# A change to a kernel

A Trainium2 kernel in raw Bass. Each change is traced through the code before it is run; then its result is given, and at the end why.

## The inputs

The reference program's inputs, by name, type and shape:

~~~text
x: float32 [64, 128, 512]
ctx_2048: float32 [64, 128, 512]
mask_BxS2_bk0: bool [64, 128]
L0_ffn_G: float32 [512, 8]
L0_ffn_gate_w: float32 [8, 64, 512]
L0_ffn_up_w: float32 [8, 64, 512]
L0_ffn_down_w: float32 [8, 512, 64]
L0_ffn_lora_A: float32 [8, 16, 512]
L0_ffn_lora_B: float32 [8, 512, 16]
~~~

## The kernel

This version passes the check below. Parts that the changes do not touch are left out, as marked.

~~~python
from contextlib import ExitStack
import numpy as np
import concourse.bass as bass
from concourse import mybir
F32 = mybir.dt.float32
F32R = mybir.dt.float32r
BF16 = mybir.dt.bfloat16
I32 = mybir.dt.int32
U32 = mybir.dt.uint32
U8 = mybir.dt.uint8
ALU = mybir.AluOpType
ACT = mybir.ActivationFunctionType
AX = mybir.AxisListType
B, S, D = 64, 128, 512
P = 128
KD = D // P
E, FE, R = 8, 64, 16
TOK = B * S
EPS = 1e-5
BIG = 1e30
SCALE = 1.0 / np.sqrt(float(D))
# ... lines 22 to 28 stand in the diff
SINKS = 2 * E - 1
# ... lines 30 to 42 stand in the diff
        def sb_of(held, name, shape, dt=F32):
            return held.enter_context(nc.sbuf_tensor(name, [P] + shape, dt))
        def sb(name, shape, dt=F32):
            return sb_of(stack, name, shape, dt)
        def sem(name):
# ... lines 48 to 88 stand in the diff
            place = sb_of(sweep, "place", [TB, 2, E])
        xb, hb = sb("xb", [RI, XW]), sb("hb", [RH, D])
        hT = sb("hT", [2, KD, P])
        th, gg = sb("th", [2, FE]), sb("gg", [2, KG])
        ggT_hi, ggT_lo = sb("ggT_hi", [2, P], F32R), sb("ggT_lo", [2, P], F32R)
        x1_rows = [nc.dram_tensor(f"x1_rows{k}", (ROWS, XW), F32).ap() for k in range(2)]
        x_loaded = [sem(f"x_loaded{i}") for i in range(RX)]
        cc_loaded = [sem(f"cc_loaded{i}") for i in range(RC)]
        const_loaded, g_loaded, wg_loaded, dn_loaded, dn_hi_ready, dn_lo_ready = map(
            sem, ("const_loaded", "g_loaded", "wg_loaded", "dn_loaded", "dn_hi_ready", "dn_lo_ready"))
        mask_loaded = sem("mask_loaded")
        set_up, pad_set, before_ready = sem("set_up"), sem("pad_set"), sem("before_ready")
        st1_done, mv1_ready, rstd1_step, xn_ready = map(sem, ("st1_done", "mv1_ready", "rstd1_step", "xn_ready"))
        xT_done, xnT_ready, scores_done = map(sem, ("xT_done", "xnT_ready", "scores_done"))
# ... lines 103 to 113 stand in the diff
        padded = [sem(f"padded{k}") for k in range(2)]
        sinks_set = sem("sinks_set")
        x1_loaded = [sem(f"x1_loaded{i}") for i in range(RI)]
        out_stored = [sem(f"out_stored{i}") for i in range(RI)]
        h_ready, hT_done, hT_ready, gu_done, th_ready, t1_ready, gg_ready, ggT_done, hi_ready, lo_ready, y_done, z_ready = map(
            sem, ("h_ready", "hT_done", "hT_ready", "gu_done", "th_ready", "t1_ready", "gg_ready", "ggT_done", "hi_ready", "lo_ready",
                  "y_done", "z_ready"))
        def left(q, ring):
            return 16 * (q // ring)
        def all_left(n, slot, ring):
# ... lines 124 to 130 stand in the diff
            return t - stage if 0 <= t - stage < 2 * NQ else None
        block = stack.enter_context(nc.Block())
        @block.sync
        def _(sp):
            def load_x(n):
                if n >= RX:
                    sp.wait_ge(x1_ready, n - RX + 1)
                sp.dma_start(x_sb[:, n % RX, :], x[n]).then_inc(x_loaded[n % RX], 16)
# ... lines 139 to 145 stand in the diff
            load_cc(0)
            load_x(3)
# ... lines 148 to 158 left out
            for n in range(5, B):
                if n + 6 < B:
# ... lines 161 to 167 left out
            def pad_x1(e):
                at = sp.value_load(fill_i[0:1, e:e + 1], min_val=0, max_val=NOWHERE - P)
                sp.dma_start(x1_rows[0][bass.ds(at, P), :], pad[:]).then_inc(padded[0], 16)
            def set_sink(i):
                at = sp.value_load(fill_i[0:1, E + i:E + i + 1], min_val=0, max_val=NOWHERE - P) if i < E else NOWHERE + (i - E) * P
# ... lines 173 to 201 left out
            for i in range(RI):
                sp.wait_ge(out_stored[i], all_left(2 * NQ, i, RI))
        @block.tensor
        def _(pe):
            def turn_x(n):
                pe.wait_ge(xn_ready, n + 1)
                if n >= 1:
                    pe.wait_ge(xnT_ready, n)
# ... lines 210 to 270 stand in the diff
                if in_sweep(t, 2):
# ... lines 272 to 290 stand in the diff
                if q >= 2:
                    pe.wait_ge(hT_ready, q - 1)
                for k in range(KD):
                    mm = pe.transpose(hT_ps[q % 2][:, k * P:(k + 1) * P], hb[:, q % RH, k * P:(k + 1) * P], ident)
                mm.then_inc(hT_done, 1)
            def expert_at(q):
                k, at = divmod(q, NQ)
                return pe.value_load(table_i[0:1, k, at:at + 1], min_val=0, max_val=(E - 1) * WE)
            def gate_up(q, at):
# ... lines 300 to 302 left out
                for k in range(KD):
                    mm = pe.matmul(gu_ps[q % 2][:, 0:GU], hT[:, q % 2, k, :], wg_flat[:, bass.ds(at + k * GU, GU)], start=(k == 0), stop=(k == KD - 1))
# ... lines 305 to 334 left out
        def _(act):
            def keep_xT(n):
                act.wait_ge(xT_done, n + 1)
                if n >= 2:
                    act.wait_ge(scores_done, n - 1)
                act.copy(xnT[:, n % 2, :, :], xT_ps[:].rearrange("p (k s) -> p k s", k=KD)).then_inc(xnT_ready, 1)
            def keep_pT(n):
                act.wait_ge(pT_done, n + 1)
# ... lines 343 to 359 stand in the diff
                if n >= 2:
                    act.wait_ge(xT_done, n - 1)
                act.activation(xn[:, n % 2, :], x_sb[:, n % RX, :], ACT.Identity, scale=rstd1[:, m % 2, b:b + 1],
                               bias=shift1[:, m % 2, b:b + 1]).then_inc(xn_ready, 1)
            def down_hi(e):
                if e == 0:
                    act.wait_ge(dn_loaded, 16)
                act.copy(dn_hi[0:KG, e, 0:D], dn_raw[0:KG, e, :]).then_inc(dn_hi_ready, 1)
            def softmax_exp(n):
                act.wait_ge(masked_ready, n + 1)
                if n >= 2:
                    act.wait_ge(pT_done, n - 1)
                    act.wait_ge(rinv_ready, n - 1)
# ... lines 373 to 379 stand in the diff
            act.dma_start(g_sb[:], g).then_inc(g_loaded, 16)
# ... lines 381 to 389 stand in the diff
                if in_sweep(t, 1):
# ... lines 391 to 404 stand in the diff
                act.wait_ge(pad_set, 2)
                act.wait_ge(fill_ready, 1)
                for e in range(E // 2):
                    at = act.value_load(fill_i[0:1, e:e + 1], min_val=0, max_val=NOWHERE - P)
                    act.dma_start(x1_rows[0][bass.ds(at, P), :], pad[:]).then_inc(padded[0], 16)
            pad_x1()
            def normalise(q):
# ... lines 412 to 415 left out
                act.activation(hb[:, q % RH, :], xb[:, i, 0:D], ACT.Identity, scale=xb[:, i, RSTD:RSTD + 1],
                               bias=xb[:, i, SHIFT:SHIFT + 1]).then_inc(h_ready, 1)
# ... lines 418 to 445 left out
        def _(dve):
            def stats_x(n):
                m, b = divmod(n, TB)
                dve.wait_ge(x_loaded[n % RX], 16 * (n // RX + 1))
                if n >= 2:
                    dve.wait_ge(mv1_ready, n - 1)
                dve.bn_stats(st1[:, n % 2, :], x_sb[:, n % RX, :]).then_inc(st1_done, 1)
                if m >= 2:
                    dve.wait_ge(rstd1_step, norms_done(n - 2 * TB))
                dve.wait_ge(st1_done, n + 1)
                dve.bn_aggr(mv1[:, m % 2, b, :], st1[:, n % 2, :]).then_inc(mv1_ready, 1)
            def mask_rows():
                dve.wait_ge(mask_loaded, 16)
                dve.tensor_reduce(any_sb[0:B, :], mask_sb[0:B, :], AX.X, ALU.max).then_inc(any_ready, 1)
# ... lines 460 to 466 stand in the diff
                    dve.wait_ge(prob_ready, n - 1)
                dve.tensor_tensor_reduce(masked[:, n % 2, :], sc_ps[:, 0:S], zeros[:], -SCALE, 3e38, ALU.add, ALU.min,
                                         rowmin[:, n % 2, :]).then_inc(masked_ready, 1)
            def row_weights(n):
                dve.wait_ge(prob_ready, n + 1)
                if n >= 2:
                    dve.wait_ge(x1_ready, n - 1)
                dve.reciprocal(rinv[:, n % 2, :], rowsum[:, n % 2, :]).then_inc(rinv_ready, 1)
            def add_readout(n):
                m, b = divmod(n, TB)
                dve.wait_ge(rinv_ready, n + 1)
                dve.wait_ge(readout_done, n + 1)
                if n >= RE and b == 0:
# ... lines 480 to 486 stand in the diff
                if n >= 2:
                    dve.wait_ge(mv2_ready, n - 1)
# ... lines 489 to 497 stand in the diff
            def slots_of(m):
# ... lines 499 to 516 stand in the diff
                dve.tensor_tensor(hot[:, m % 2, 0:TB, :].rearrange("p b (k e) -> p b k e", k=2),
# ... lines 518 to 552 stand in the diff
                if in_sweep(t, -5):
# ... lines 554 to 612 stand in the diff
                if q >= 2:
                    dve.wait_ge(gg_ready, q - 1)
                dve.scalar_tensor_tensor(out=t1[:, j, 0:FE], in0=th[:, j, :], scalar=1.0, in1=gu_ps[j][:, 0:FE],
                                         op0=ALU.add, op1=ALU.mult).then_inc(t1_ready, 1)
# ... lines 617 to 619 left out
                dve.tensor_tensor(gg[:, j, :], t1[:, j, :], gu_ps[j][:, FE:GU], ALU.mult).then_inc(gg_ready, 1)
            def gated_lo(q):
# ... lines 622 to 624 left out
                dve.tensor_tensor(ggT_lo[0:KG, q % 2, :], gT_ps[0:KG, 0:P], ggT_hi[0:KG, q % 2, :].bitcast(F32), ALU.subtract).then_inc(lo_ready, 1)
            def weigh_expert(q):
                row = xb[:, q % RI, :]
# ... lines 628 to 644 left out
        def _(pool):
            def norms_x(i):
                lo, hi = norm_groups[i]
                m, b = divmod(lo, TB)
# ... lines 649 to 677 stand in the diff
            def scatter_x1(n, k):
# ... lines 679 to 685 stand in the diff
                row = xb[:, q % RI, :]
                pool.wait_ge(z_ready, q + 1)
                if q < NQ:
                    pool.indirect_dma_start(out=out[:, :], out_offset=rows_at(row, TOKEN), in_=row[:, 0:D], in_offset=None,
                                            bounds_check=TOK - 1, oob_is_err=False).then_inc(out_stored[q % RI], 16)
                else:
# ... lines 692 to 697 stand in the diff
            pool.wait_ge(set_up, 1)
            norms_x(0)
            pool.wait_ge(pad_set, 1)
            pool.wait_ge(const_loaded, 16)
            pool.tensor_scalar(pad[:, TOKEN:TOKEN + 1].bitcast(I32), const_sb[:, PART:PART + 1], float(TOK), None, ALU.add)
# ... lines 703 to 719 stand in the diff
                if q == NQ:
# ... lines 721 to 724 left out
def kernel(x, ctx_2048, mask_BxS2_bk0, L0_ffn_G, L0_ffn_gate_w, L0_ffn_up_w, L0_ffn_down_w, L0_ffn_lora_A, L0_ffn_lora_B):
    import concourse.bacc as bacc
# ... lines 727 to 746 stand in the diff
    consts[:, SINK:SINK + SINKS] = np.arange(P)[:, None] + P * np.arange(SINKS)
    consts[:, IDS:IDS + TB] = np.arange(P)[:, None] + P * np.arange(TB)
    arrays = {"x": x, "cc": cc, "mask": mask, "wg": into, "dn": back, "g": g, "consts": consts}
    arrays = {f"in_{n}": np.ascontiguousarray(a) for n, a in arrays.items()}
    nc = bacc.Bacc("TRN2", target_bir_lowering=False, num_devices=1)
    args = [nc.dram_tensor(n, a.shape, mybir.dt.from_np(a.dtype), kind="ExternalInput").ap() for n, a in arrays.items()]
    args.append(nc.dram_tensor("out_x", (TOK + SINKS * P, D), F32, kind="ExternalOutput").ap())
    xattn_moe(nc, *args)
    return run_bass_kernel_spmd(nc, [arrays], core_ids=[0]).results[0]["out_x"][:TOK].reshape(B, S, D)
~~~

## The check

Each version is built for the chip and then run in the instruction-level simulator with its race detector on. The run must end, and the outputs must be finite and agree with the reference within bounds. A version can fail by a data race, a semaphore race, a deadlock, NaN or inf, wrong values, a read of memory that it has not written, or a refusal by the build. The simulator fills memory that was never written with NaN and refuses most reads of bytes that still belong to an earlier tile.

## Change 1, to the kernel above

~~~diff
--- before.py
+++ after.py
@@ -22,7 +22,7 @@
 TB = 4
 NB = B // TB
 REGION = TOK + 2 * P
-NOWHERE = E // 2 * REGION
+NOWHERE = E * REGION
 ROWS = NOWHERE + (E - 1) * P
 XW, SHIFT, RSTD, W1, ROW1, W2, ROW2, TOKEN = 520, 512, 513, 514, 515, 516, 517, 518
 NQ = TOK // P + E - 1
@@ -30,13 +30,15 @@
 GU = 2 * FE + R
 KG = FE + R
 WE = KD * GU
-SWEEP = B + 11
+SWEEP = B + 8
 TICKS = 2 * NQ + 3
 RX, RC, RE = 11, 5, 16
+CG, CT = D, D + E
+CW = CT + KD * (S + E)
 RI, RH = 16, 3
 F = E + 1
-IDENT, BEFORE, BASE, SIGN, BLOCK0, STEP, IOTA, UPTO, PART, IDS, SINK = np.cumsum(
-    [0, P, P, E, E, F, F, E, F * F, 1, TB]).tolist()
+IDENT, BEFORE, BASE, BLOCK0, IOTA, UPTO, PART, IDS, SINK = np.cumsum(
+    [0, P, P, 2 * E, F, E, F * F, 1, TB]).tolist()
 NCONST = SINK + SINKS
 def xattn_moe(nc, x, cc, mask, wg, dn, g, consts, out):
     with ExitStack() as stack:
@@ -48,41 +50,44 @@
             return stack.enter_context(nc.semaphore(name))
         def bank(name):
             return stack.enter_context(nc.psum_tensor(name, [P, 512], F32))
-        banks = [bank(f"bank{i}") for i in range(8)]
-        xT_ps, sc_ps, pT_ps, h2T_ps = banks[0], banks[1], banks[2], banks[5]
-        rd_ps, rt_ps = banks[3:5], banks[6:8]
-        hT_ps, gu_ps, gT_ps, y_ps = banks[0:2], banks[2:4], banks[4], banks[5:7]
+        bank0, bank1, bank2, bank3 = (bank(f"bank{i}") for i in range(4))
+        rd_ps = [stack.enter_context(nc.psum_tensor(f"rd{i}", [P, 1024], F32)) for i in range(2)]
+        RD, RG = 256, 768
+        xT_ps, sc_ps, pT_ps, rt_ps = bank0, bank1, bank2, bank3
+        PROD, TOTAL = 128, 256
+        hT_ps, gu_ps, gT_ps, y_ps = (bank0, bank1), (bank2, bank3), rd_ps[0][:, 0:512], (rd_ps[1][:, 0:512], rd_ps[1][:, 512:1024])
         wg_sb = sb("wg_sb", [E, WE])
         dn_hi, dn_lo = sb("dn_hi", [E, WE], F32R), sb("dn_lo", [E, WE], F32R)
         wg_flat, hi_flat, lo_flat = (w[:].rearrange("p e f -> p (e f)") for w in (wg_sb, dn_hi, dn_lo))
-        g_sb = sb("g_sb", [KD, E])
+        g_sb, g_mean, avg = sb("g_sb", [KD, E]), sb("g_mean", [E]), sb("avg", [P])
         const_sb = sb("const_sb", [NCONST])
         ident = const_sb[:, IDENT:IDENT + P]
         before, ones, tile_of = sb("before", [P], BF16), sb("ones", [P], BF16), sb("tile_of", [B], BF16)
+        base = sb("base", [2 * E], BF16)
         nhalf4 = sb("nhalf4", [TB])
         pad, zeros = sb("pad", [XW]), sb("zeros", [S])
         t1 = sb("t1", [2, KG])
         counts, blocks = sb("counts", [2, E], I32), sb("blocks", [2, F], I32)
         ends2, ends, past = sb("ends2", [2, F, F]), sb("ends", [2, F]), sb("past", [2, E])
-        fill, begins, first_row = sb("fill", [2, E]), sb("begins", [2, F]), sb("first_row", [2, F])
+        begins, first_row = sb("begins", [2, F]), sb("first_row", [2, F])
         jump, jumps = sb("jump", [2, E]), sb("jumps", [2])
         expert, table = sb("expert", [2]), sb("table", [4])
         table_i, fill_i, sink_i = sb("table_i", [4, P], I32), sb("fill_i", [2 * E], I32), sb("sink_i", [SINKS, 2], I32)
         with ExitStack() as sweep:
             dn_raw = sb_of(sweep, "dn_raw", [E, D])
             x_sb = sb_of(sweep, "x_sb", [RX, D])
-            cc_sb = sb_of(sweep, "cc_sb", [RC, 2, D])
+            cc_sb = sb_of(sweep, "cc_sb", [RC, CW])
             mask_sb, any_sb = sb_of(sweep, "mask_sb", [S], U8), sb_of(sweep, "any_sb", [1])
-            bias, valid = sb_of(sweep, "bias", [S], BF16), sb_of(sweep, "valid", [B])
+            bias, valid = sb_of(sweep, "bias", [S + E], BF16), sb_of(sweep, "valid", [B])
             st1, mv1, var1, rstd1 = sb_of(sweep, "st1", [2, 6]), sb_of(sweep, "mv1", [2, TB, 2]), sb_of(sweep, "var1", [TB]), sb_of(sweep, "rstd1", [2, TB])
             neg1, shift1 = sb_of(sweep, "neg1", [TB]), sb_of(sweep, "shift1", [2, TB])
+            std1, xg, lg = sb_of(sweep, "std1", [2, TB]), sb_of(sweep, "xg", [2, E]), sb_of(sweep, "lg", [2, TB, E])
             xn, xnT = sb_of(sweep, "xn", [2, D]), sb_of(sweep, "xnT", [2, KD, P])
             masked, rowmin = sb_of(sweep, "masked", [2, S]), sb_of(sweep, "rowmin", [2, 1])
             prob, rowsum, rinv = sb_of(sweep, "prob", [2, S]), sb_of(sweep, "rowsum", [2, 1]), sb_of(sweep, "rinv", [2, 1])
             pT = sb_of(sweep, "pT", [2, S])
             xe = sb_of(sweep, "xe", [RE, XW])
             st2 = sb_of(sweep, "st2", [2, 6])
-            h2, h2T = sb_of(sweep, "h2", [2, D]), sb_of(sweep, "h2T", [2, KD, P])
             top, which = sb_of(sweep, "top", [TB, E]), sb_of(sweep, "which", [TB, E], U32)
             lexp, lsum, linv = sb_of(sweep, "lexp", [TB, E]), sb_of(sweep, "lsum", [TB]), sb_of(sweep, "linv", [TB])
             hot = sb_of(sweep, "hot", [2, TB + 1, 2 * E], BF16)
@@ -103,11 +108,12 @@
         any_ready, valid_done, valid_ready, bias_ready = map(sem, ("any_ready", "valid_done", "valid_ready", "bias_ready"))
         masked_ready, prob_ready, rinv_ready = map(sem, ("masked_ready", "prob_ready", "rinv_ready"))
         pT_done, pT_ready, readout_done, x1_ready = map(sem, ("pT_done", "pT_ready", "readout_done", "x1_ready"))
-        st2_done, mv2_ready, eps_added, rstd2_step, h2_ready = map(sem, ("st2_done", "mv2_ready", "eps_added", "rstd2_step", "h2_ready"))
-        h2T_done, h2T_ready, logits_done = map(sem, ("h2T_done", "h2T_ready", "logits_done"))
-        top_ready, which_ready, gap_ready, lexp_ready, hot_ready = map(sem, ("top_ready", "which_ready", "gap_ready", "lexp_ready", "hot_ready"))
-        lsum_ready, linv_ready, count_done, signed_ready, place_step, row_ready, seen_ready, token_ready = map(
-            sem, ("lsum_ready", "linv_ready", "count_done", "signed_ready", "place_step", "row_ready", "seen_ready", "token_ready"))
+        st2_done, mv2_ready, rstd2_step = map(sem, ("st2_done", "mv2_ready", "rstd2_step"))
+        avg_set, mean_done, mean_ready, g_centred = map(sem, ("avg_set", "mean_done", "mean_ready", "g_centred"))
+        prod_done, prod_ready, part_ready, logit_ready = map(sem, ("prod_done", "prod_ready", "part_ready", "logit_ready"))
+        top_ready, which_ready, gap_step, lexp_ready, hot_ready = map(sem, ("top_ready", "which_ready", "gap_step", "lexp_ready", "hot_ready"))
+        lsum_ready, linv_ready, count_done, place_ready, row_ready, seen_ready, token_ready, weight_ready = map(
+            sem, ("lsum_ready", "linv_ready", "count_done", "place_ready", "row_ready", "seen_ready", "token_ready", "weight_ready"))
         x1_scattered = [[sem(f"x1_scattered{k}_{i}") for i in range(RE // TB)] for k in range(2)]
         total_done, tab_step, table_ready, tabT_done, tabT_ready, fill_ready = map(
             sem, ("total_done", "tab_step", "table_ready", "tabT_done", "tabT_ready", "fill_ready"))
@@ -124,7 +130,7 @@
             return 16 * len(range(slot, n, ring))
         norm_groups = [(0, 1), (1, TB)] + [(n, n + TB) for n in range(TB, B, TB)]
         def norms_done(n):
-            return 4 * next(i + 1 for i, (lo, hi) in enumerate(norm_groups) if n < hi)
+            return 5 * next(i + 1 for i, (lo, hi) in enumerate(norm_groups) if n < hi)
         def in_sweep(t, stage):
             return 0 <= t - stage < B
         def in_tick(t, stage):
@@ -139,7 +145,7 @@
             def load_cc(n):
                 if n >= RC:
                     sp.wait_ge(readout_done, n - RC + 1)
-                sp.dma_start(cc_sb[:, n % RC, :, :], cc[n]).then_inc(cc_loaded[n % RC], 16)
+                sp.dma_start(cc_sb[:, n % RC, :], cc[n]).then_inc(cc_loaded[n % RC], 16)
             load_x(0)
             load_x(1)
             load_x(2)
@@ -210,61 +216,66 @@
                 for k in range(KD):
                     mm = pe.transpose(xT_ps[:, k * P:(k + 1) * P], xn[:, n % 2, k * P:(k + 1) * P], ident)
                 mm.then_inc(xT_done, 1)
+            def by_feature(n, k, width):
+                at = CT + k * (S + E)
+                return cc_sb[:, n % RC, at:at + width]
             def scores(n):
                 pe.wait_ge(xnT_ready, n + 1)
                 pe.wait_ge(cc_loaded[n % RC], 16 * (n // RC + 1))
                 if n >= 1:
                     pe.wait_ge(masked_ready, n)
+                    pe.wait_ge(part_ready, n)
                 else:
                     pe.wait_ge(bias_ready, 2)
                     pe.wait_ge(before_ready, 1)
-                pe.matmul(sc_ps[:, 0:S], tile_of[:, n:n + 1].broadcast_to([P, S]), bias[:], start=True, stop=False)
+                pe.matmul(sc_ps[:, 0:S + E], tile_of[:, n:n + 1].broadcast_to([P, S]), bias[:], start=True, stop=False)
                 for k in range(KD):
-                    mm = pe.matmul(sc_ps[:, 0:S], xnT[:, n % 2, k, :], cc_sb[:, n % RC, 1, k * S:(k + 1) * S], start=False, stop=(k == KD - 1))
+                    mm = pe.matmul(sc_ps[:, 0:S + E], xnT[:, n % 2, k, :], by_feature(n, k, S + E), start=False, stop=(k == KD - 1))
                 mm.then_inc(scores_done, 1)
+            def context_by_g(n):
+                pe.wait_ge(cc_loaded[n % RC], 16 * (n // RC + 1))
+                if n == 0:
+                    pe.wait_ge(g_centred, 1)
+                if n >= 1:
+                    pe.wait_ge(pT_ready, n)
+                for k in range(KD):
+                    mm = pe.matmul(pT_ps[:, PROD:PROD + E], by_feature(n, k, S), g_sb[:, k, :], start=(k == 0), stop=(k == KD - 1))
+                mm.then_inc(prod_done, 1)
             def turn_prob(n):
                 pe.wait_ge(prob_ready, n + 1)
-                if n >= 1:
-                    pe.wait_ge(pT_ready, n)
+                pe.wait_ge(prod_ready, n + 1)
                 pe.transpose(pT_ps[:, 0:S], prob[:, n % 2, :], ident).then_inc(pT_done, 1)
             def readout(n):
                 pe.wait_ge(pT_ready, n + 1)
-                if n >= 2:
+                pe.wait_ge(prod_ready, n + 1)
+                if n >= 2:
+                    pe.wait_ge(logit_ready, n - 1)
                     pe.wait_ge(x1_ready, n - 1)
-                pe.matmul(rd_ps[n % 2][:], pT[:, n % 2, :], cc_sb[:, n % RC, 0, :], start=True, stop=True).then_inc(readout_done, 1)
-            def turn_h2(n):
-                pe.wait_ge(h2_ready, n + 1)
-                if n >= 1:
-                    pe.wait_ge(h2T_ready, n)
-                for k in range(KD):
-                    mm = pe.transpose(h2T_ps[:, k * P:(k + 1) * P], h2[:, n % 2, k * P:(k + 1) * P], ident)
-                mm.then_inc(h2T_done, 1)
-            def logits(n):
-                m, b = divmod(n, TB)
-                pe.wait_ge(h2T_ready, n + 1)
-                if n == 0:
-                    pe.wait_ge(g_loaded, 16)
-                    pe.wait_ge(valid_ready, 1)
-                if b == 0 and m >= 2:
-                    pe.wait_ge(signed_ready, m - 1)
-                for k in range(KD):
-                    mm = pe.matmul(rt_ps[m % 2][:, b * E:(b + 1) * E], h2T[:, n % 2, k, :], g_sb[:, k, :], start=(k == 0), stop=(k == KD - 1))
-                mm.then_inc(logits_done, 1)
+                pe.matmul(rd_ps[n % 2][:, RD:512], pT[:, n % 2, :], cc_sb[:, n % RC, 0:512 - RD], start=True, stop=True)
+                pe.matmul(rd_ps[n % 2][:, 512:RG + E], pT[:, n % 2, :], cc_sb[:, n % RC, 512 - RD:CT], start=True, stop=True).then_inc(readout_done, 1)
             def rank(m):
                 i, width = m % 2, 2 * E
-                counted = rt_ps[i][:, 64:64 + TB * width]
+                counted = rt_ps[:, 0:TB * width]
                 pe.wait_ge(hot_ready, m + 1)
                 pe.wait_ge(seen_ready, m + 1)
                 if m == 0:
-                    pe.wait_ge(before_ready, 2)
+                    pe.wait_ge(before_ready, 3)
+                if m >= 1:
+                    pe.wait_ge(place_ready, m)
                 chosen = hot[:, i, 0:TB, :].rearrange("p b f -> p (b f)")
-                pe.matmul(counted, before[:], chosen, start=True, stop=False)
+                pe.matmul(counted, ones[:], base[:].rearrange("p (b f) -> p b f", b=1).broadcast_to([P, TB, width]), start=True, stop=False)
+                pe.matmul(counted, before[:], chosen, start=False, stop=False)
                 for back in range(1, TB):
                     pe.matmul(counted[:, back * width:], ones[:], chosen[:, 0:(TB - back) * width], start=False, stop=False)
                 pe.matmul(counted, ones[:], hot[:, i, TB:TB + 1, :].broadcast_to([P, TB, width]), start=False, stop=True).then_inc(count_done, 1)
             pe.wait_ge(const_loaded, 16)
             pe.wait_ge(any_ready, 1)
-            pe.matmul(rt_ps[0][:, 0:B], any_sb[0:B, :].broadcast_to([B, P]), ident[0:B, 0:B], start=True, stop=True).then_inc(valid_done, 1)
+            pe.matmul(rt_ps[:, 0:B], any_sb[0:B, :].broadcast_to([B, P]), ident[0:B, 0:B], start=True, stop=True).then_inc(valid_done, 1)
+            pe.wait_ge(avg_set, 1)
+            pe.wait_ge(g_loaded, 16)
+            for k in range(KD):
+                mm = pe.matmul(pT_ps[:, PROD:PROD + E], avg[:], g_sb[:, k, :], start=(k == 0), stop=(k == KD - 1))
+            mm.then_inc(mean_done, 1)
             for t in range(SWEEP):
                 if in_sweep(t, 1):
                     scores(t - 1)
@@ -272,19 +283,17 @@
                     turn_prob(t - 2)
                 if in_sweep(t, 0):
                     turn_x(t)
-                if in_sweep(t, 5):
-                    logits(t - 5)
-                if in_sweep(t, 10) and (t - 10) % TB == 0:
-                    rank((t - 10) // TB)
+                if in_sweep(t, 1):
+                    context_by_g(t - 1)
                 if in_sweep(t, 2):
                     readout(t - 2)
-                if in_sweep(t, 4):
-                    turn_h2(t - 4)
+                if in_sweep(t, 6) and (t - 6) % TB == 0:
+                    rank((t - 6) // TB)
             pe.wait_ge(seen_ready, NB + 1)
-            pe.matmul(rt_ps[NB % 2][:, 0:2 * E], ones[:], hot[:, NB % 2, TB, :], start=True, stop=True).then_inc(total_done, 1)
+            pe.matmul(pT_ps[:, TOTAL:TOTAL + 2 * E], ones[:], hot[:, NB % 2, TB, :], start=True, stop=True).then_inc(total_done, 1)
             pe.wait_ge(table_ready, 1)
             for k in range(4):
-                mm = pe.matmul(rt_ps[1][0:1, k * P:(k + 1) * P], table[:, k:k + 1], ident, start=True, stop=True)
+                mm = pe.matmul(bank0[0:1, k * P:(k + 1) * P], table[:, k:k + 1], ident, start=True, stop=True)
             mm.then_inc(tabT_done, 1)
             def turn_h(q):
                 pe.wait_ge(h_ready, q + 1)
@@ -343,17 +352,15 @@
                 if n >= 2:
                     act.wait_ge(readout_done, n - 1)
                 act.activation(pT[:, n % 2, :], pT_ps[:, 0:S], ACT.Copy, scale=valid[:, n:n + 1]).then_inc(pT_ready, 1)
-            def keep_h2T(n):
-                act.wait_ge(h2T_done, n + 1)
-                if n >= 2:
-                    act.wait_ge(logits_done, n - 1)
-                act.copy(h2T[:, n % 2, :, :], h2T_ps[:].rearrange("p (k s) -> p k s", k=KD)).then_inc(h2T_ready, 1)
-            def normalise_x1(n):
-                act.wait_ge(rstd2_step, 2 * n + 2)
-                if n >= 2:
-                    act.wait_ge(h2T_done, n - 1)
-                act.activation(h2[:, n % 2, :], xe[:, n % RE, 0:D], ACT.Identity, scale=xe[:, n % RE, RSTD:RSTD + 1],
-                               bias=xe[:, n % RE, SHIFT:SHIFT + 1]).then_inc(h2_ready, 1)
+            def keep_part(n):
+                m, b = divmod(n, TB)
+                act.wait_ge(masked_ready, n + 1)
+                if n >= 2:
+                    act.wait_ge(logit_ready, n - 1)
+                act.activation(xg[:, n % 2, :], sc_ps[:, S:S + E], ACT.Copy, scale=std1[:, m % 2, b:b + 1]).then_inc(part_ready, 1)
+            def keep_prod(n):
+                act.wait_ge(prod_done, n + 1)
+                act.copy(cc_sb[:, n % RC, CG:CT], pT_ps[:, PROD:PROD + E]).then_inc(prod_ready, 1)
             def normalise_x(n):
                 m, b = divmod(n, TB)
                 act.wait_ge(rstd1_step, norms_done(n))
@@ -373,7 +380,7 @@
                 act.activation(prob[:, n % 2, :], masked[:, n % 2, :], ACT.Exp, scale=-1.0, bias=rowmin[:, n % 2, :],
                                accum_out=rowsum[:, n % 2, :]).then_inc(prob_ready, 1)
             def router_exp(m):
-                act.wait_ge(gap_ready, m + 1)
+                act.wait_ge(gap_step, 2 * m + 2)
                 act.activation(lexp[:], lexp[:], ACT.Exp).then_inc(lexp_ready, 1)
             act.dma_start(mask_sb[0:B, :], mask).then_inc(mask_loaded, 16)
             act.dma_start(const_sb[:], consts).then_inc(const_loaded, 16)
@@ -381,9 +388,11 @@
             act.wait_ge(const_loaded, 16)
             act.copy(tile_of[:], ident[:, 0:B]).then_inc(before_ready, 1)
             act.copy(before[:], const_sb[:, BEFORE:BEFORE + P]).then_inc(before_ready, 1)
+            act.copy(base[:], const_sb[:, BASE:BASE + 2 * E]).then_inc(before_ready, 1)
             normalise_x(0)
             act.wait_ge(valid_done, 1)
-            act.copy(valid[:], rt_ps[0][:, 0:B]).then_inc(valid_ready, 1)
+            act.copy(valid[:], rt_ps[:, 0:B]).then_inc(valid_ready, 1)
+            act.wait_ge(valid_ready, 1)
             for t in range(SWEEP):
                 if in_sweep(t, 2):
                     keep_pT(t - 2)
@@ -391,14 +400,14 @@
                     softmax_exp(t - 1)
                 if in_sweep(t, 0):
                     keep_xT(t)
-                if in_sweep(t, 9) and (t - 9) % TB == 0:
-                    router_exp((t - 9) // TB)
-                if in_sweep(t, 3):
-                    normalise_x1(t - 3)
+                if in_sweep(t, 1):
+                    keep_part(t - 1)
+                if in_sweep(t, 7) and (t - 7) % TB == 0:
+                    router_exp((t - 7) // TB)
+                if in_sweep(t, 1):
+                    keep_prod(t - 1)
                 if in_sweep(t, -1):
                     normalise_x(t + 1)
-                if in_sweep(t, 4):
-                    keep_h2T(t - 4)
                 if t % 4 == 1 and t // 4 - 4 in range(E):
                     down_hi(t // 4 - 4)
             def pad_x1():
@@ -460,7 +469,7 @@
                 dve.memset(bias[:], 0.0).then_inc(bias_ready, 1)
                 dve.wait_ge(any_ready, 1)
                 dve.wait_ge(bias_ready, 1)
-                dve.tensor_scalar(bias[0:B, :], mask_sb[0:B, :], any_sb[0:B, :], BIG, ALU.subtract, ALU.mult).then_inc(bias_ready, 1)
+                dve.tensor_scalar(bias[0:B, 0:S], mask_sb[0:B, :], any_sb[0:B, :], BIG, ALU.subtract, ALU.mult).then_inc(bias_ready, 1)
             def mask_scores(n):
                 dve.wait_ge(scores_done, n + 1)
                 if n >= 2:
@@ -480,7 +489,7 @@
                     slots = RE // TB
                     dve.wait_ge(x1_scattered[0][m % slots], 16 * TB * (m // slots))
                     dve.wait_ge(x1_scattered[1][m % slots], 16 * TB * (m // slots))
-                dve.scalar_tensor_tensor(out=xe[:, n % RE, 0:D], in0=rd_ps[n % 2][:], scalar=rinv[:, n % 2, :], in1=x_sb[:, n % RX, :],
+                dve.scalar_tensor_tensor(out=xe[:, n % RE, 0:D], in0=rd_ps[n % 2][:, RD:RG], scalar=rinv[:, n % 2, :], in1=x_sb[:, n % RX, :],
                                          op0=ALU.mult, op1=ALU.add).then_inc(x1_ready, 1)
             def stats_x1(n):
                 dve.wait_ge(x1_ready, n + 1)
@@ -489,9 +498,15 @@
                 dve.bn_stats(st2[:, n % 2, :], xe[:, n % RE, 0:D]).then_inc(st2_done, 1)
                 dve.wait_ge(st2_done, n + 1)
                 dve.bn_aggr(xe[:, n % RE, SHIFT:RSTD + 1], st2[:, n % 2, :]).then_inc(mv2_ready, 1)
-                dve.wait_ge(mv2_ready, n + 1)
-                var = xe[:, n % RE, RSTD:RSTD + 1]
-                dve.tensor_scalar(var, var, EPS, None, ALU.add).then_inc(eps_added, 1)
+            def add_logits(n):
+                m, b = divmod(n, TB)
+                dve.wait_ge(part_ready, n + 1)
+                dve.wait_ge(readout_done, n + 1)
+                dve.wait_ge(rinv_ready, n + 1)
+                if m >= 2 and b == 0:
+                    dve.wait_ge(which_ready, m - 1)
+                dve.scalar_tensor_tensor(out=lg[:, m % 2, b, :], in0=rd_ps[n % 2][:, RG:RG + E], scalar=rinv[:, n % 2, :], in1=xg[:, n % 2, :],
+                                         op0=ALU.mult, op1=ALU.add).then_inc(logit_ready, 1)
             def down_lo(e):
                 dve.wait_ge(dn_hi_ready, e + 1)
                 dve.tensor_tensor(dn_lo[0:KG, e, 0:D], dn_raw[0:KG, e, :], dn_hi[0:KG, e, 0:D].bitcast(F32), ALU.subtract).then_inc(dn_lo_ready, 1)
@@ -499,18 +514,17 @@
                 at = TB * m % RE
                 return slice(at, at + TB)
             def pick(m):
-                ps = rt_ps[m % 2]
-                dve.wait_ge(logits_done, TB * m + TB)
+                dve.wait_ge(logit_ready, TB * m + TB)
                 if m >= 1:
-                    dve.wait_ge(lexp_ready, m)
+                    dve.wait_ge(gap_step, 2 * m)
                 for b in range(TB):
-                    op = dve.max(top[:, b, :], ps[:, b * E:(b + 1) * E])
+                    op = dve.max(top[:, b, :], lg[:, m % 2, b, :])
                 op.then_inc(top_ready, 1)
                 dve.wait_ge(top_ready, m + 1)
                 if m >= 1:
                     dve.wait_ge(hot_ready, m)
                 for b in range(TB):
-                    op = dve.max_index(which[:, b, :], top[:, b, :], ps[:, b * E:(b + 1) * E])
+                    op = dve.max_index(which[:, b, :], top[:, b, :], lg[:, m % 2, b, :])
                 op.then_inc(which_ready, 1)
             def choose(m):
                 dve.wait_ge(which_ready, m + 1)
@@ -518,35 +532,49 @@
                                   which[:, :, 0:2].rearrange("p b (k o) -> p b k o", o=1).broadcast_to([P, TB, 2, E]),
                                   const_sb[:, IOTA:IOTA + E].rearrange("p (b k e) -> p b k e", b=1, k=1).broadcast_to([P, TB, 2, E]),
                                   ALU.is_equal).then_inc(hot_ready, 1)
-                dve.tensor_tensor(lexp[:], top[:], top[:, :, 0:1].broadcast_to([P, TB, E]), ALU.subtract).then_inc(gap_ready, 1)
+            def gaps(m):
+                if m >= 1:
+                    dve.wait_ge(lsum_ready, m)
+                dve.tensor_tensor(lexp[:], top[:], top[:, :, 0:1].broadcast_to([P, TB, E]), ALU.subtract).then_inc(gap_step, 1)
+                dve.wait_ge(gap_step, 2 * m + 1)
+                dve.wait_ge(rstd2_step, 2 * m + 2)
+                dve.tensor_tensor(lexp[:], lexp[:], xe[:, slots_of(m), RSTD:RSTD + 1].broadcast_to([P, TB, E]), ALU.mult).then_inc(gap_step, 1)
             def seen(m):
                 dve.wait_ge(hot_ready, m + 1)
                 with nc.allow_low_precision(reason="counts of at most B tokens are exact in bf16"):
                     dve.tensor_reduce(hot[:, 1 - m % 2, TB, :], hot[:, m % 2, :, :].rearrange("p b f -> p f b"), AX.X, ALU.add).then_inc(seen_ready, 1)
+            def locate(m):
+                counted = rt_ps[:, 0:TB * 2 * E]
+                dve.wait_ge(count_done, m + 1)
+                dve.wait_ge(hot_ready, m + 1)
+                if m >= 1:
+                    dve.wait_ge(row_ready, m)
+                dve.tensor_tensor(place[:].rearrange("p b k e -> p (b k e)"), counted, hot[:, m % 2, 0:TB, :].rearrange("p b f -> p (b f)"),
+                                  ALU.mult).then_inc(place_ready, 1)
+                dve.wait_ge(place_ready, m + 1)
+                with nc.allow_low_precision(reason="one row number and zeros, exact in float32"):
+                    dve.tensor_reduce(xe[:, slots_of(m), ROW1:ROW2 + 1:2].bitcast(I32), place[:], AX.X, ALU.add).then_inc(row_ready, 1)
             def weigh(m):
+                own = slots_of(m)
                 dve.wait_ge(lexp_ready, m + 1)
                 dve.tensor_reduce(lsum[:], lexp[:], AX.X, ALU.add).then_inc(lsum_ready, 1)
+                dve.scalar_tensor_tensor(out=xe[:, own, SHIFT], in0=xe[:, own, SHIFT], scalar=-1.0, in1=xe[:, own, RSTD], op0=ALU.mult, op1=ALU.mult)
                 dve.wait_ge(lsum_ready, m + 1)
                 dve.reciprocal(linv[:], lsum[:]).then_inc(linv_ready, 1)
                 dve.wait_ge(linv_ready, m + 1)
-                dve.scalar_tensor_tensor(out=xe[:, slots_of(m), W1:W2 + 1:2], in0=lexp[:, :, 0:2], scalar=0.5,
+                dve.scalar_tensor_tensor(out=xe[:, own, W1:W2 + 1:2], in0=lexp[:, :, 0:2], scalar=0.5,
                                          in1=linv[:].rearrange("p (b o) -> p b o", o=1).broadcast_to([P, TB, 2]),
-                                         op0=ALU.mult, op1=ALU.mult)
-            def locate(m):
-                ps = rt_ps[m % 2][:, 64:64 + 2 * E * TB].rearrange("p (b k e) -> p (b k) e", b=TB, k=2)
-                sign = const_sb[:, SIGN:SIGN + E].rearrange("p (b e) -> p b e", b=1).broadcast_to([P, 2 * TB, E])
-                dve.wait_ge(count_done, m + 1)
-                if m >= 1:
-                    dve.wait_ge(row_ready, m)
-                dve.tensor_tensor(place[:].rearrange("p b k e -> p (b k) e"), ps, sign, ALU.mult).then_inc(signed_ready, 1)
-            def find_rows(m):
-                dve.wait_ge(place_step, 2 * m + 2)
-                with nc.allow_low_precision(reason="one row number and zeros, exact in float32"):
-                    dve.tensor_reduce(xe[:, slots_of(m), ROW1:ROW2 + 1:2].bitcast(I32), place[:], AX.X, ALU.add).then_inc(row_ready, 1)
+                                         op0=ALU.mult, op1=ALU.mult).then_inc(weight_ready, 1)
+            def centre_g():
+                dve.wait_ge(mean_done, 1)
+                dve.tensor_copy(g_mean[:], pT_ps[:, PROD:PROD + E]).then_inc(mean_ready, 1)
+                dve.wait_ge(mean_ready, 1)
+                dve.tensor_tensor(g_sb[:], g_sb[:], g_mean[:].rearrange("p (k e) -> p k e", k=1).broadcast_to([P, KD, E]), ALU.subtract).then_inc(g_centred, 1)
             dve.memset(hot[:, 0, TB, :], 0.0).then_inc(seen_ready, 1)
             dve.memset(zeros[:], 0.0)
             stats_x(0)
             mask_rows()
+            centre_g()
             for n in range(1, 5):
                 stats_x(n)
             for t in range(SWEEP):
@@ -554,59 +582,58 @@
                     stats_x(t + 5)
                 if in_sweep(t, 1):
                     mask_scores(t - 1)
-                if in_sweep(t, 9) and (t - 9) % TB == 0:
-                    pick((t - 9) // TB)
-                    choose((t - 9) // TB)
-                    seen((t - 9) // TB)
-                if in_sweep(t, 10) and (t - 10) % TB == 0:
-                    locate((t - 10) // TB)
-                    weigh((t - 10) // TB)
-                if in_sweep(t, 11) and (t - 11) % TB == 0:
-                    find_rows((t - 11) // TB)
+                if in_sweep(t, 6) and (t - 6) % TB == 0:
+                    pick((t - 6) // TB)
+                    choose((t - 6) // TB)
+                    seen((t - 6) // TB)
+                if in_sweep(t, 7) and (t - 7) % TB == 0:
+                    gaps((t - 7) // TB)
+                    locate((t - 7) // TB)
                 if t % 4 == 2 and t // 4 - 4 in range(E):
                     down_lo(t // 4 - 4)
                 if in_sweep(t, 2):
                     row_weights(t - 2)
+                    add_logits(t - 2)
                     add_readout(t - 2)
                     stats_x1(t - 2)
+                if in_sweep(t, 7) and (t - 7) % TB == 0:
+                    weigh((t - 7) // TB)
             def of_expert(at, n=E):
                 return const_sb[:, at:at + n].rearrange("p (k e) -> p k e", k=1).broadcast_to([P, 2, n])
-            total = rt_ps[NB % 2][:, 0:2 * E].rearrange("p (k e) -> p k e", k=2)
+            total = pT_ps[:, TOTAL:TOTAL + 2 * E].rearrange("p (k e) -> p k e", k=2)
             upto = const_sb[:, UPTO:UPTO + F * F].rearrange("p (k e f) -> p k e f", k=1, e=F).broadcast_to([P, 2, F, F])
             q_here = const_sb[:, PART:PART + 1]
             dve.memset(blocks[:, :, E], 0)
             dve.wait_ge(total_done, 1)
             dve.tensor_scalar(counts[:], total, float(P - 1), None, ALU.add).then_inc(tab_step, 1)
-            dve.tensor_tensor(fill[:], total, of_expert(SIGN), ALU.mult).then_inc(tab_step, 1)
+            dve.tensor_tensor(fill_i[:].rearrange("p (k e) -> p k e", k=2), total, of_expert(BLOCK0), ALU.add).then_inc(fill_ready, 1)
             dve.wait_ge(tab_step, 1)
             dve.tensor_scalar(blocks[:, :, 0:E], counts[:], 7, None, ALU.logical_shift_right).then_inc(tab_step, 1)
             dve.wait_ge(tab_step, 2)
-            dve.tensor_tensor(fill_i[:].rearrange("p (k e) -> p k e", k=2), fill[:], of_expert(BLOCK0), ALU.add).then_inc(fill_ready, 1)
+            dve.tensor_tensor(ends2[:], blocks[:].rearrange("p k (o e) -> p k o e", o=1).broadcast_to([P, 2, F, F]), upto, ALU.mult).then_inc(tab_step, 1)
             dve.wait_ge(tab_step, 3)
-            dve.tensor_tensor(ends2[:], blocks[:].rearrange("p k (o e) -> p k o e", o=1).broadcast_to([P, 2, F, F]), upto, ALU.mult).then_inc(tab_step, 1)
+            dve.tensor_reduce(ends[:], ends2[:], AX.X, ALU.add).then_inc(tab_step, 1)
             dve.wait_ge(tab_step, 4)
-            dve.tensor_reduce(ends[:], ends2[:], AX.X, ALU.add).then_inc(tab_step, 1)
-            dve.wait_ge(tab_step, 5)
             dve.tensor_tensor(begins[:], ends[:], blocks[:], ALU.subtract).then_inc(tab_step, 1)
             dve.tensor_scalar(past[:], ends[:, :, 0:E], q_here, None, ALU.is_le).then_inc(tab_step, 1)
+            dve.wait_ge(tab_step, 5)
+            dve.tensor_scalar(begins[:], begins[:], q_here, -float(P), ALU.subtract, ALU.mult).then_inc(tab_step, 1)
             dve.wait_ge(tab_step, 6)
-            dve.scalar_tensor_tensor(out=begins[:], in0=begins[:], scalar=q_here, in1=of_expert(STEP, F), op0=ALU.subtract, op1=ALU.mult).then_inc(tab_step, 1)
+            dve.tensor_reduce(expert[:], past[:], AX.X, ALU.add).then_inc(tab_step, 1)
             dve.wait_ge(tab_step, 7)
-            dve.tensor_reduce(expert[:], past[:], AX.X, ALU.add).then_inc(tab_step, 1)
+            dve.tensor_tensor(first_row[:], begins[:], of_expert(BLOCK0, F), ALU.add).then_inc(tab_step, 1)
             dve.wait_ge(tab_step, 8)
-            dve.tensor_tensor(first_row[:], begins[:], of_expert(BLOCK0, F), ALU.add).then_inc(tab_step, 1)
+            dve.tensor_scalar(table[:, 0:2], expert[:], float(E - 1), float(WE), ALU.min, ALU.mult).then_inc(tab_step, 1)
             dve.wait_ge(tab_step, 9)
-            dve.tensor_scalar(table[:, 0:2], expert[:], float(E - 1), float(WE), ALU.min, ALU.mult).then_inc(tab_step, 1)
-            dve.wait_ge(tab_step, 10)
             dve.tensor_tensor(jump[:], first_row[:, :, 1:], first_row[:, :, 0:E], ALU.subtract).then_inc(tab_step, 1)
+            dve.wait_ge(tab_step, 11)
+            dve.tensor_tensor(jump[:], jump[:], past[:], ALU.mult).then_inc(tab_step, 1)
             dve.wait_ge(tab_step, 12)
-            dve.tensor_tensor(jump[:], jump[:], past[:], ALU.mult).then_inc(tab_step, 1)
+            dve.tensor_reduce(jumps[:], jump[:], AX.X, ALU.add).then_inc(tab_step, 1)
             dve.wait_ge(tab_step, 13)
-            dve.tensor_reduce(jumps[:], jump[:], AX.X, ALU.add).then_inc(tab_step, 1)
-            dve.wait_ge(tab_step, 14)
             dve.tensor_tensor(table[:, 2:4], jumps[:], first_row[:, :, 0], ALU.add).then_inc(table_ready, 1)
             dve.wait_ge(tabT_done, 1)
-            dve.tensor_copy(table_i[0:1, :, :], rt_ps[1][0:1, :].rearrange("p (k q) -> p k q", k=4)).then_inc(tabT_ready, 1)
+            dve.tensor_copy(table_i[0:1, :, :], bank0[0:1, :].rearrange("p (k q) -> p k q", k=4)).then_inc(tabT_ready, 1)
             def gated(q):
                 j = q % 2
                 dve.wait_ge(th_ready, q + 1)
@@ -649,29 +676,24 @@
                 own = slice(b, b + hi - lo)
                 pool.wait_ge(mv1_ready, hi)
                 if i >= 1:
-                    pool.wait_ge(rstd1_step, 4 * i)
+                    pool.wait_ge(rstd1_step, 5 * i)
                 pool.tensor_scalar(var1[:, own], mv1[:, m % 2, own, 1], EPS, None, ALU.add).then_inc(rstd1_step, 1)
                 pool.tensor_scalar(neg1[:, own], mv1[:, m % 2, own, 0], -1.0, None, ALU.mult).then_inc(rstd1_step, 1)
                 if m >= 2:
                     pool.wait_ge(xn_ready, TB * (m - 1))
-                pool.wait_ge(rstd1_step, 4 * i + 2)
+                    pool.wait_ge(part_ready, TB * (m - 1))
+                pool.wait_ge(rstd1_step, 5 * i + 2)
                 pool.tensor_tensor(rstd1[:, m % 2, own], var1[:, own], nhalf4[:, own], ALU.pow).then_inc(rstd1_step, 1)
-                pool.wait_ge(rstd1_step, 4 * i + 3)
+                pool.wait_ge(rstd1_step, 5 * i + 3)
                 pool.tensor_tensor(shift1[:, m % 2, own], neg1[:, own], rstd1[:, m % 2, own], ALU.mult).then_inc(rstd1_step, 1)
-            def norm_x1(n):
-                scale, shift = xe[:, n % RE, RSTD:RSTD + 1], xe[:, n % RE, SHIFT:SHIFT + 1]
-                pool.wait_ge(eps_added, n + 1)
-                pool.tensor_tensor(scale, scale, nhalf4[:, 0:1], ALU.pow).then_inc(rstd2_step, 1)
-                pool.wait_ge(rstd2_step, 2 * n + 1)
-                pool.tensor_scalar(shift, shift, scale, -1.0, ALU.mult, ALU.mult).then_inc(rstd2_step, 1)
-            def places(m):
-                base = const_sb[:, BASE:BASE + E].rearrange("p (b e) -> p b e", b=1).broadcast_to([P, 2 * TB, E])
-                spots = place[:].rearrange("p b k e -> p (b k) e")
+                pool.tensor_tensor(std1[:, m % 2, own], var1[:, own], rstd1[:, m % 2, own], ALU.mult).then_inc(rstd1_step, 1)
+            def norms_x1(m):
                 at = TB * m % RE
-                pool.wait_ge(signed_ready, m + 1)
-                pool.tensor_tensor(spots, spots, base, ALU.add).then_inc(place_step, 1)
-                pool.wait_ge(place_step, 2 * m + 1)
-                pool.tensor_tensor(spots, spots, hot[:, m % 2, 0:TB, :].rearrange("p b (k e) -> p (b k) e", k=2), ALU.mult).then_inc(place_step, 1)
+                scale = xe[:, at:at + TB, RSTD]
+                pool.wait_ge(mv2_ready, TB * m + TB)
+                pool.tensor_scalar(scale, scale, EPS, None, ALU.add).then_inc(rstd2_step, 1)
+                pool.wait_ge(rstd2_step, 2 * m + 1)
+                pool.tensor_tensor(scale, scale, nhalf4[:], ALU.pow).then_inc(rstd2_step, 1)
                 pool.tensor_scalar(xe[:, at:at + TB, TOKEN].bitcast(I32), const_sb[:, IDS:IDS + TB], float(TB * P * m), None, ALU.add).then_inc(token_ready, 1)
             def rows_at(row, at):
                 return bass.IndirectOffsetOnAxis(ap=row[:, at:at + 1].bitcast(I32), axis=0)
@@ -679,7 +701,7 @@
                 m, row = n // TB, xe[:, n % RE, :]
                 pool.wait_ge(row_ready, m + 1)
                 pool.wait_ge(token_ready, m + 1)
-                pool.wait_ge(rstd2_step, 2 * n + 2)
+                pool.wait_ge(weight_ready, m + 1)
                 pool.indirect_dma_start(out=x1_rows[k][:, :], out_offset=rows_at(row, (ROW1, ROW2)[k]), in_=row, in_offset=None,
                                         bounds_check=ROWS - 1, oob_is_err=False).then_inc(x1_scattered[k][m % (RE // TB)], 16)
             def scatter_out(q):
@@ -692,6 +714,7 @@
                     pool.indirect_dma_start(out=out[:, :], out_offset=rows_at(row, TOKEN), in_=row[:, 0:D], in_offset=None,
                                             bounds_check=TOK + SINKS * P - 1, oob_is_err=True, compute_op=ALU.add).then_inc(out_stored[q % RI], 16)
             pool.memset(nhalf4[:], -0.5).then_inc(set_up, 1)
+            pool.memset(avg[:], 1.0 / D).then_inc(avg_set, 1)
             pool.memset(xe[:, :, TOKEN + 1:XW], 0.0)
             pool.memset(ones[:], 1.0)
             pool.memset(pad[:], 0.0).then_inc(pad_set, 1)
@@ -703,17 +726,15 @@
             pool.memset(sink_i[:, :, 1], 0)
             pool.tensor_scalar(sink_i[:, :, 0], const_sb[:, SINK:SINK + SINKS], float(TOK), None, ALU.add).then_inc(pad_set, 1)
             norms_x(1)
-            for t in range(SWEEP + 4):
+            for t in range(SWEEP + TB):
                 if t % TB == 2 and t // TB + 1 < NB:
                     norms_x(t // TB + 2)
-                if in_sweep(t, 10) and (t - 10) % TB == 0:
-                    places((t - 10) // TB)
-                if in_sweep(t, 2):
-                    norm_x1(t - 2)
-                if in_sweep(t, 11):
-                    scatter_x1(t - 11, 0)
-                    if t - 11 < B - TB:
-                        scatter_x1(t - 11, 1)
+                if in_sweep(t, 6) and (t - 6) % TB == 0:
+                    norms_x1((t - 6) // TB)
+                if in_sweep(t, 8):
+                    scatter_x1(t - 8, 0)
+                    if t - 8 < B - TB:
+                        scatter_x1(t - 8, 1)
             for n in range(B - TB, B):
                 scatter_x1(n, 1)
             for q in range(2 * NQ):
@@ -727,20 +748,19 @@
     from concourse.bass_utils import run_bass_kernel_spmd
     x, ctx = np.asarray(x), np.asarray(ctx_2048)
     mask = np.asarray(mask_BxS2_bk0)
-    by_feature = ctx.transpose(0, 2, 1).reshape(B, KD, P, S).transpose(0, 2, 1, 3).reshape(B, P, D)
-    cc = np.concatenate([ctx, by_feature], 2).reshape(B, P, 2, D)
+    g = np.asarray(L0_ffn_G).reshape(KD, P, E).transpose(1, 0, 2)
+    by_feature = ctx.transpose(0, 2, 1).reshape(B, KD, P, S).transpose(0, 2, 1, 3)
+    by_feature = np.concatenate([by_feature, np.broadcast_to(g, (B, P, KD, E))], 3).reshape(B, P, KD * (S + E))
+    cc = np.concatenate([ctx, np.zeros((B, P, E), np.float32), by_feature], 2)
     into = np.concatenate([np.asarray(w) for w in (L0_ffn_gate_w, L0_ffn_up_w, L0_ffn_lora_A)], 1)
     into = into.transpose(2, 0, 1).reshape(KD, P, E, GU).transpose(1, 2, 0, 3).reshape(P, E, KD * GU)
     back = np.concatenate([np.asarray(w).transpose(2, 0, 1) for w in (L0_ffn_down_w, L0_ffn_lora_B)], 0)
-    g = np.asarray(L0_ffn_G).reshape(KD, P, E).transpose(1, 0, 2)
     consts = np.zeros((P, NCONST), np.float32)
     consts[:, IDENT:IDENT + P] = np.eye(P)
     consts[:, BEFORE:BEFORE + P] = np.triu(np.ones((P, P)), 1)
-    low, odd = np.arange(E) // 2 * REGION, np.arange(E) % 2
-    consts[:, BASE:BASE + E] = low + odd * (REGION - 1)
-    consts[:, SIGN:SIGN + E] = 1 - 2 * odd
-    consts[:, BLOCK0:BLOCK0 + F] = np.append(low + odd * (REGION - P), NOWHERE)
-    consts[:, STEP:STEP + F] = np.append(P * (2 * odd - 1), -P)
+    first = np.arange(E) * REGION
+    consts[0, BASE:BASE + 2 * E] = np.tile(first, 2)
+    consts[:, BLOCK0:BLOCK0 + F] = np.append(first, NOWHERE)
     consts[:, IOTA:IOTA + E] = np.arange(E)
     consts[:, UPTO:UPTO + F * F] = np.tril(np.ones((F, F))).reshape(-1)
     consts[:, PART] = np.arange(P)
~~~

### Trace

1. The diff, in order.
- Constants: NOWHERE = E*REGION, SWEEP = 72, CG/CT/CW = 512/520/1064; SIGN and STEP go; BASE widens to 2E.
- Allocation: four single banks plus two `[P,1024]` PSUM tensors. New `g_mean, avg, base, std1, xg, lg`; `fill, h2, h2T` go; `bias` is S+E wide.
- Semaphores: new mean, prod, part, logit, gap_step, place_ready and weight_ready; `norms_done` counts 5 per group.
- PE: scores are 136 wide; `context_by_g` added; readout is two matmuls; h2 transposes and logits go; rank takes its base from a matmul; mean matmul added; total moves to bank2 and the table to bank0.
- ACT: `keep_part`, `keep_prod` and `base` added, `valid_ready` waited; h2 work goes.
- DVE: `add_logits`, `gaps`, `centre_g` added; `locate` and `weigh` rewritten; `tab_step` renumbered.
- Pool: `std1`, batched `norms_x1`, scatter at stage 8; `places` goes.
- Host: cc layout and constants.

2. Layout. Offsets: IDENT 0, BEFORE 128, BASE 256, BLOCK0 272, IOTA 281, UPTO 289, PART 370, IDS 371, SINK 375, NCONST 390. PSUM is 4 + 2×2 = 8 banks. `cc_sb` is 5×1064×4 = 21280 bytes against 20480, while h2 and h2T free 8192, so SBUF use falls.

3. Readout operands. `rd_ps[..][:, RD:512]` takes cc 0:256; `512:RG+E` = 512:776 is 264 columns and takes cc 256:520. Each matmul stays in one bank (the Trainium skill, on PSUM, requires that). DVE reads 256:768 over two banks; the skill's advanced details allow one instruction to read several PSUM banks. Later, gT is bank 4 and y banks 6 and 7, all distinct.

4. Is the algebra right? xn has zero mean, so xn·G = rstd1·(x·Gc), with Gc = G − mean. Times std1 = (var+eps)·rstd1 that is x·Gc. The readout adds rinv·(prob·(ctx·Gc)), masked by valid exactly as the residual is. Multiplying gaps by rstd2 > 0 after the choice leaves the order intact. `avg` is 1/512 summed over four k, the true mean. Rounding changes slightly; a near tie could flip, at roughly 1e-6 scale.

5. bank2, first trips. The mean group writes 128:136, DVE reads it in `centre_g`, and `context_by_g(0)` waits `g_centred` 1. ACT `keep_prod(0)` follows `prod_done` 1; `turn_prob(0)` waits `prod_ready` 1; `keep_pT(0)` reads; `context_by_g(1)` waits `pT_ready` 1. A middle n = 30 has `turn_prob(29)` (waits prod_ready 30) ahead of `context_by_g(30)` (waits pT_ready 30) in tick 31. PE and ACT alternate strictly. The total matmul comes after `readout(63)`, which waited pT_ready 64 and prod_ready 64.

6. bank1. DVE reads 0:128, and `keep_part(n)` waits `masked_ready` n+1 before ACT reads 128:136, so there is no ACT/DVE collision. `scores(n)` waits masked_ready n and part_ready n. The bias memset covers 136 columns and the mask write only 0:128, so the added columns start from zero.

7. cc columns 512:520. The DMA puts zeros there, PE waits cc_loaded, then prod_done leads to the ACT write, and readout waits prod_ready. Refill waits readout_done n−RC+1, after both. Are g_sb's in-place subtraction and the mean matmul ordered? `mean_done` separates them.

8. rd banks and rings. `readout(n)` waits logit_ready n−1 and x1_ready n−1, so both DVE readers of n−2 are done. `xg` reuse waits logit_ready n−1; `lg` reuse waits which_ready m−1; `std1` reuse waits part_ready 4(m−1), so batch m−2 is finished. `keep_part` needs std1: ACT passed `norms_done(n)`, all five increments, in `normalise_x(n)`.

9. bank3. Valid is written by PE and copied by ACT; rank(0) waits hot_ready 1, which follows logits, part_ready and ACT's `valid_ready` wait. `rank(m)` waits place_ready m. `base` is behind before_ready 3. Values are i·8448 = i·33·256; 7·33 = 231 fits bf16's 8 significant bits, so they are exact. Only row 0 is nonzero, so `ones` broadcasts it once.

10. `hot` reuse. `seen(m)` overwrites the slot rank(m−1) reads; locate(m−1), at tick 4m+3, already waited count_done m, ahead of tick 4m+6. `choose(m)` is covered likewise.

11. Removed waits and xe. `eps_added` goes; Pool adds EPS after mv2_ready 4m+4, pow waits 2m+1, and DVE `gaps` waits rstd2_step 2m+2. The SHIFT op in `weigh` reads bn_aggr's mean: Pool waited mv2_ready, so DVE's rstd2 wait carries that completion. It has no increment, but the later strict-FIFO DVE op raises weight_ready, which the scatter waits. Row and token are behind row_ready and token_ready. Columns 512 to 518 are all written; 519 is memset.

12. lexp. `gaps(m)` waits lsum_ready m, its second op waits 2m+1, ACT waits 2m+2, and `weigh` waits lexp_ready. `pick(m)` waits gap_step 2m for `top`. All increments are from DVE in order.

13. Could ticks deadlock? At tick 4m+6 DVE chooses after mask_scores, whose scores PE issues first; PE rank comes last in its tick. At 4m+7 gaps needs Pool tick 4m+6, whose norms_x needs stats from DVE tick 4m+6; locate needs rank from 4m+6; weigh needs ACT router_exp, which needs only gaps. add_logits before weigh needs keep_part(t−2) from tick t−1 and readout, which needs keep_prod(t−2), also tick t−1. Pool scatter at 4m+8 needs weigh at 4m+7. The last m = 15 falls at ticks 66 and 67, and the scatter ends at 71. Startup: centre_g waits PE, which needs any_ready (already issued), avg_set and two DMAs. No cycle.

14. Table. Counting gives counts 1, blocks 2, ends2 3, ends 4, begins 5, past 6, scaled 7, expert 8, first_row 9, table 10, jump 11, jump·past 12, jumps 13. Each wait covers its producer. (begin−q)·(−128)+start is the block row. fill peaks at 7·8448+8192 = 67328, under NOWHERE−P = 67456; the furthest null block ends at NOWHERE+896 = ROWS.

15. bank0 after the sweep. xT's last reader is covered by scores(63)'s xnT_ready 64. The table copy by DVE now shares a bank with hT_ps[0]. Could turn_h(0) overtake it? It waits h_ready 1, from ACT after an x1 load whose row comes from table_i. The load's own wait is among lines left out, but those lines are unchanged and had to wait for the same table_i. The old bank was free later, so this is the tightest reuse; banks 2 to 7 end before the table chain.

16. Weighing. No certain fault remains. The riskiest new access is bank0 shared by table and hT, closed by `pe.wait_ge(h_ready, q + 1)` through the table-dependent load; next is the cc column write, closed by `pe.wait_ge(prod_ready, n + 1)`. Residual risk is a near-tie flip in routing or an unseen line. The forecast is a pass.

Verdict before the run: it passes the check (chance of passing: 86 in 100).

### Result

The version passed the check. It also gave the right result on a Trainium2 chip.

## Why change 1 passed

A near version failed with a data race:

~~~text
PsumBankConflict: PSUM bank conflict (core 0): Activation READ(bank3) and the earlier PE WRITE(bank3) both use PSUM bank 3, partitions 0-31, and nothing orders them: the earlier instruction is PE instruction #5 and engine Activation is only synchronized with PE instructions through #1.
Prior Instruction I-2699 :  PE Matmult out=[dt.float32@bank3_set+128:[[512, 128], [1, 8]]] in=[dt.float32@g_sb_set+24:[[32, 128], [1, 8]], dt.float32@avg_set:[[128, 128], [1, 128]]] start_tensor_calc=False stop_tensor_calc=True tile_size=(128, 128) tile_position=(0, 0)  update:S[mean_done]++1
[cut]
~~~

From that version to this one (the hunks that bear on the fault; 9 others are left out):

~~~diff
--- before.py
+++ after.py
@@ -55,6 +55,5 @@
         RD, RG = 256, 768
         xT_ps, sc_ps, pT_ps, rt_ps = bank0, bank1, bank2, bank3
-        SCORE = (0, 256)
-        COUNT, PROD, VALID, TOTAL = (0, 64), (128, 136), 256, 384
+        PROD, TOTAL = 128, 256
         hT_ps, gu_ps, gT_ps, y_ps = (bank0, bank1), (bank2, bank3), rd_ps[0][:, 0:512], (rd_ps[1][:, 0:512], rd_ps[1][:, 512:1024])
         wg_sb = sb("wg_sb", [E, WE])
@@ -275,9 +271,9 @@
             pe.wait_ge(const_loaded, 16)
             pe.wait_ge(any_ready, 1)
-            pe.matmul(rt_ps[:, VALID:VALID + B], any_sb[0:B, :].broadcast_to([B, P]), ident[0:B, 0:B], start=True, stop=True).then_inc(valid_done, 1)
+            pe.matmul(rt_ps[:, 0:B], any_sb[0:B, :].broadcast_to([B, P]), ident[0:B, 0:B], start=True, stop=True).then_inc(valid_done, 1)
             pe.wait_ge(avg_set, 1)
             pe.wait_ge(g_loaded, 16)
             for k in range(KD):
-                mm = pe.matmul(rt_ps[:, PROD[0]:PROD[0] + E], avg[:], g_sb[:, k, :], start=(k == 0), stop=(k == KD - 1))
+                mm = pe.matmul(pT_ps[:, PROD:PROD + E], avg[:], g_sb[:, k, :], start=(k == 0), stop=(k == KD - 1))
             mm.then_inc(mean_done, 1)
             for t in range(SWEEP):
@@ -396,5 +392,5 @@
             normalise_x(0)
             act.wait_ge(valid_done, 1)
-            act.copy(valid[:], rt_ps[:, VALID:VALID + B]).then_inc(valid_ready, 1)
+            act.copy(valid[:], rt_ps[:, 0:B]).then_inc(valid_ready, 1)
             act.wait_ge(valid_ready, 1)
             for t in range(SWEEP):
@@ -572,5 +568,5 @@
             def centre_g():
                 dve.wait_ge(mean_done, 1)
-                dve.tensor_copy(g_mean[:], rt_ps[:, PROD[0]:PROD[0] + E]).then_inc(mean_ready, 1)
+                dve.tensor_copy(g_mean[:], pT_ps[:, PROD:PROD + E]).then_inc(mean_ready, 1)
                 dve.wait_ge(mean_ready, 1)
                 dve.tensor_tensor(g_sb[:], g_sb[:], g_mean[:].rearrange("p (k e) -> p k e", k=1).broadcast_to([P, KD, E]), ALU.subtract).then_inc(g_centred, 1)
~~~

The easiest place to break is start-up on bank 3. PE writes the valid row with `pe.matmul(rt_ps[:, 0:B], ...)`. ACT waits only `act.wait_ge(valid_done, 1)` before copying `rt_ps[:, 0:B]`, while PE may go on to the four mean matmuls.

Here those target bank 2: `mm = pe.matmul(pT_ps[:, PROD:PROD + E], avg[:], g_sb[:, k, :], ...)`. The next PE write to bank 3 is `rank(0)`. It waits `hot_ready`, which depends on logits, hence on `part_ready`, which ACT raises after the valid copy.

The near version kept the mean in `rt_ps[:, PROD[0]:PROD[0] + E]`, with the valid row at column 256 of the same bank. The message names both sides. The prior instruction is the write at +128 reading `g_sb_set+24`, so k = 3, raising `mean_done`. It is PE #5, after the valid matmul and three other mean matmuls. ACT is synchronised only through #1. The text of the ACT read is cut, but it is the valid copy: #1 is the valid matmul that raises `valid_done`, and `act.copy(valid[:], ...)` is the bank 3 read that waits on nothing later from PE.

The deciding rule is in the message: accesses by two engines to one bank and the same partitions conflict when nothing orders them. The message does not mention columns; the Trainium skill's PSUM page gives the rule by bank and quadrant, and says that disjoint columns of a bank still collide. Bank 2 is handed on by `mean_done`, `g_centred`, `prod_ready` and `pT_ready`.

The trace in hindsight. The forecast was right. Steps 5 and 9 decide it: the mean group sits in bank 2, and bank 3 passes from the valid copy to `rank(0)`. The trace never set the mean matmul against the valid copy, and step 16 ranked bank 0 as riskiest instead.

Step 13, "the scatter ends at 71": that holds only for k = 0. The k = 1 loop part stops at tick 67 (n = 59), and n = 60 to 63 follow the loop.

Step 15, "banks 2 to 7 end before the table chain": DVE's first two table operations, `counts` and `fill_i`, read `total` in bank 2.

Step 12, "All increments are from DVE in order": that holds for `gap_step` and `lsum_ready`, but ACT raises `lexp_ready`, in `router_exp`. The waits that the step lists still order `lexp` between DVE and ACT.

Step 15 rests on left-out load lines. The pass settles the doubts about near ties and bank 0 for the tested inputs.

To carry over. When a new PSUM product is added or moved, list every other engine's access to that whole bank, start-up copies included, and find the wait that orders each pair. Disjoint columns do not separate them.
